# A change to a kernel

A Trainium2 kernel in raw Bass. Each change is traced through the code before it is run; then its result is given, and at the end why.

## The inputs

The reference program's inputs, by name, type and shape:

~~~text
x: float32 [128, 32, 512]
itok_B_0_15: int32 [128]
itok_B_3_7: int32 [128]
itok_B_2_6: int32 [128]
itok_B_0_7: int32 [128]
itok_B_2182_4065: int32 [128]
_lenS: int32 [128]
L0_cond_weights: float32 [16, 32, 32]
L1_cond_A: float32 [8, 512, 16]
L1_cond_B: float32 [8, 16, 512]
L2_cond_W_gate: float32 [1376, 512]
L2_cond_W_up: float32 [1376, 512]
L2_cond_W_down: float32 [512, 1376]
L2_cond_A_gate: float32 [1, 16, 16, 512]
L2_cond_B_gate: float32 [1, 16, 1376, 16]
L2_cond_A_up: float32 [1, 16, 16, 512]
L2_cond_B_up: float32 [1, 16, 1376, 16]
L2_cond_A_down: float32 [1, 16, 16, 1376]
L2_cond_B_down: float32 [1, 16, 512, 16]
L3_cond_W_sess: float32 [8, 32, 64]
L3_cond_b_sess: float32 [8, 64]
L3_cond_W2: float32 [64, 32]
L3_cond_b2: float32 [32]
~~~

## The kernel

This version passes the check below. Parts that the changes do not touch are left out, as marked.

~~~python
BATCH, CH, T = 128, 32, 512
P = 128
NBG = P // CH
G = BATCH // NBG
KH = T // P
F = 1376
FC = -(-F // P)
FLAST = F - (FC - 1) * P
RK = 16
NA1, NA2, NS = 8, 16, 8
HID = 64
BLOCKS = [(0, 512), (512, 512), (1024, F - 1024)]
BROW = 2 * F + T
AGU, AGD = 2 * KH * RK, FC * RK
FQ = 16
FP = F // FQ
def build(nc, bass, mybir, x, c0, c1, c2, c3, seqlen, chans, W0, A1, B1, Wg, Wu, Wd, Ag, Bg, Au, Bu,
          Ad, Bd, W3, b3, W2, b2, out):
    from contextlib import ExitStack
    F32, R32, I32, I16 = mybir.dt.float32, mybir.dt.float32r, mybir.dt.int32, mybir.dt.int16
    ALU, ACT = mybir.AluOpType, mybir.ActivationFunctionType
    ctx = ExitStack()
    with ctx:
        ctx.enter_context(nc.allow_non_contiguous_dma(reason="small tables, once"))
        def sb(name, shape, dt):
            return ctx.enter_context(nc.sbuf_tensor(name, shape, dt))
        def sem(name):
            return ctx.enter_context(nc.semaphore(name))
# ... lines 29 to 42 stand in the diff
        w0i = sb("w0i", [P, P], F32)
# ... lines 44 to 54 stand in the diff
        x2h, x2l = sb("x2h", [P, T], R32), sb("x2l", [P, T], R32)
# ... lines 56 to 76 stand in the diff
                n = 4
                for s in shape[1:]:
                    n *= s
# ... lines 80 to 83 left out
        st = at(at_w)
# ... lines 85 to 92 left out
        tab2 = st("tab2", [P, NA2, AGU + AGD], F32)
        tab1 = st("tab1", [P, NA1, KH * RK], F32)
        pbg = st("pbg", [FP, FQ, NA2, RK], F32)
# ... lines 96 to 101 stand in the diff
        pbd = st("pbd", [P, KH, NA2, RK], F32)
        pb1 = st("pb1", [P, KH, NA1, RK], F32)
        nwd = at(at_work)("nwd", [P, KH, F], F32)
# ... lines 105 to 107 left out
        scr_b2 = nc.dram_tensor("scr_b2", [NA2, 2, RK, BROW], F32, kind="Internal").ap()
        bank = [ctx.enter_context(nc.psum_tensor(f"bank{i}", [P, 512], F32)) for i in range(8)]
        GATE = [bank[0], bank[2], bank[0]]
# ... lines 111 to 130 stand in the diff
        s_dn = [sem(f"s_dn{j}") for j in range(3)]
# ... lines 132 to 138 stand in the diff
        s_atl = [sem(f"s_atl{j}") for j in range(3)]
        s_x3r, s_x3h, s_x3l = sem("s_x3r"), sem("s_x3h"), sem("s_x3l")
        s_gelu = [sem(f"s_gelu{j}") for j in range(2)]
        s_gh = [sem(f"s_gh{j}") for j in range(2)]
        s_gl = [sem(f"s_gl{j}") for j in range(2)]
        s_f1, s_f2, s_f3 = sem("s_f1"), sem("s_f2"), sem("s_f3")
        def seen(eng, s, count):
            if not (isinstance(count, int) and count == 0):
                eng.wait_ge(s, count)
        ring_src = {"bg1": (bg1, 0, 512), "bgd": (bgd, 0, 512)}
        for j, (f0, n) in enumerate(BLOCKS):
            ring_src[f"gate{j}"] = (bgu, f0, n)
# ... lines 151 to 166 stand in the diff
            return src[:, o:o + n], ringh[:, i, 0:n], ringl[:, i, 0:n]
        def ring_loaded(eng, u, g):
            if u == "bg1":
                eng.wait_ge(d_bg1, 64 * (g + 2))
            elif u == "bgd":
                eng.wait_ge(d_bgd, 64 * (g + 1))
            else:
                eng.wait_ge(d_bgu, 64 * (g + 1))
# ... lines 175 to 181 left out
        def weight_out(w, low):
            src = bank[w % 8]
            if w < 24:
                t, k, j = w // 12, (w % 12) // 3, w % 3
                f0, n = BLOCKS[j]
# ... lines 187 to 206 stand in the diff
        @block.sync
        def _(sp):
            for i, c in enumerate((c0, c1, c2, c3)):
                sp.dma_start(idx[i:i + 1, :], c.rearrange("(o b) -> o b", o=1)).then_inc(d_small, 16)
# ... lines 211 to 214 left out
            sp.dma_start(nbd[:], Bd[0].rearrange("a (p q) r -> p a (q r)", q=KH)).then_inc(d_bn, 16)
            sp.dma_start(nb1[:], A1.rearrange("a (p q) r -> p a (q r)", q=KH)).then_inc(d_bn, 16)
# ... lines 217 to 219 left out
            for dst, src in ((nwg, Wg), (nwu, Wu)):
                n = (FC - 1) * P
                sp.dma_start(dst[:, 0:FC - 1, :], src[0:n, :].rearrange("(c p) h -> p c h", p=P)).then_inc(d_wn, 16)
# ... lines 223 to 307 left out
            sp.wait_ge(d_out, 16 * G)
        @block.gpsimd
        def _(pool):
            nc.gpsimd.memset(w0raw[:], 0.0).then_inc(s_zero, 1)
            nc.gpsimd.memset(w3raw[:], 0.0).then_inc(s_zero, 1)
            nc.gpsimd.memset(w2raw[:], 0.0).then_inc(s_zero, 1)
            nc.gpsimd.iota(pidx[:, 0:1], pattern=[[0, 1]], base=0, channel_multiplier=1).then_inc(s_iota, 1)
            nc.gpsimd.iota(iota_t[:], pattern=[[1, T]], base=0, channel_multiplier=0).then_inc(s_iota, 1)
            nc.gpsimd.memset(ident[:], 0.0).then_inc(s_ident, 1)
# ... lines 317 to 327 stand in the diff
            pool.wait_ge(s_zero, 3)
            pool.wait_ge(s_ident, 2)
            def low(dst, src, high, s):
                nc.gpsimd.tensor_tensor(dst, src, f(high), ALU.subtract).then_inc(s, 1)
            def ring_low(u, g):
                ring_loaded(pool, u, g)
                pool.wait_ge(s_rh[u], ring_count(u, g))
                src, h, l = ring_views(u)
                low(l, src, h, s_rl[u])
# ... lines 337 to 339 left out
            def w0_low(n):
                pool.wait_ge(d_w0, 64 * (n + 1))
                seen(pool, s_w0l, n)
                nc.gpsimd.tensor_tensor(w0i[:], w0raw[:], ident[:], ALU.add).then_inc(s_w0i, 1)
# ... lines 344 to 346 left out
            def gathered_low(dst, raw, s_high, s_low, n):
                pool.wait_ge(s_high, n + 1)
                high, lo = parts(dst)
                nc.gpsimd.tensor_tensor(lo, raw[:].rearrange("p b (k r) -> p k b r", r=RK), f(high),
                                        ALU.subtract).then_inc(s_low, 1)
# ... lines 352 to 354 left out
            ring_low("bg1", -1)
            gathered_low(agu, agur, s_aguh, s_agul, 0)
            def step(g, prev, nxt):
# ... lines 358 to 365 stand in the diff
                    gathered_low(ag1, ag1r, s_ag1h, s_ag1l, g + 1)
                ring_low("gate2", g)
                ring_low("up2", g)
# ... lines 369 to 374 left out
        def _(act):
            act.wait_ge(s_zero, 3)
            for half in range(2):
                q = slice(HID * half, HID * half + HID)
                act.dma_start(w2raw[q, HID + CH * half:HID + CH * half + CH], W2).then_inc(d_small, 16)
                act.dma_start(b3t[q, :], b3.rearrange("a h -> h a")).then_inc(d_small, 16)
# ... lines 381 to 386 left out
            for u in range(11):
# ... lines 388 to 392 left out
                elif u < 5:
                    which, s = (u - 1) // 2, (u - 1) % 2
                    dst = tab2[:, 8 * s:8 * s + 8, which * KH * RK:(which + 1) * KH * RK]
                    last = nc.scalar.copy(dst.rearrange("p a (k r) -> p k a r", r=RK),
                                          src[:].rearrange("p (k a r) -> p k a r", k=KH, r=RK))
                else:
# ... lines 399 to 402 left out
                    last = nc.scalar.copy(dst.rearrange("p a (k r) -> p k a r", r=RK),
                                          src[:, 0:full * P].rearrange("p (k a r) -> p k a r", k=full, r=RK))
                    if j == 2:
                        c = FC - 1
# ... lines 407 to 412 stand in the diff
                if w == 0:
# ... lines 414 to 421 stand in the diff
                ring_loaded(act, u, g)
                ring_free(act, u, g)
                src, h, _ = ring_views(u)
                copy(h, src, s_rh[u])
# ... lines 426 to 435 left out
                copy(w0h[:], w0i[:], s_w0h)
            def gathered_high(dst, raw, d, used, s, n):
                act.wait_ge(d, 64 * (n + 1))
# ... lines 439 to 470 stand in the diff
                act.wait_ge(s_tr[j], g + 1)
                if j == 2:
                    act.wait_ge(s_dn[0], g + 1)
# ... lines 474 to 481 left out
            def gelu(half, g):
                act.wait_ge(s_h[half], g + 1)
                seen(act, s_f3, g)
                nc.scalar.activation(graw[:, half, :], HB[half][:], ACT.Gelu,
                                     bias=cols[:, 2 + half:3 + half]).then_inc(s_gelu[half], 1)
            def gelu_high(half, g):
                act.wait_ge(s_gelu[half], g + 1)
# ... lines 489 to 495 left out
            def last_layer_b(g):
                act.wait_ge(s_o, g + 1)
                act.wait_ge(s_gl[0], g + 1)
                nc.scalar.activation(graw[:, 0, :], M[:], ACT.Identity, bias=b2col[:, 0:1]).then_inc(s_f1, 1)
            def w3_high(g):
                act.wait_ge(d_w3, 64 * (g + 1))
# ... lines 502 to 547 stand in the diff
        def _(dve):
            chain = [0]
            def link(ins):
                chain[0] += 1
                ins.then_inc(s_chain, 1)
                dve.wait_ge(s_chain, chain[0])
            link(nc.vector.memset(tab2[FLAST:P, :, AGU + AGD - RK:AGU + AGD], 0.0))
            link(nc.vector.memset(mask[:], 0.0))
            for b in range(NBG):
                q = slice(CH * b, CH * b + CH)
# ... lines 558 to 570 stand in the diff
                dve.wait_ge(s_tb, u + 1)
                src = bank[u % 4]
                if u < 16:
                    t, s, q = u // 8, (u // 4) % 2, u % 4
                    dst = rows2[:, s, t * F:(t + 1) * F].rearrange("p (m q i) -> p q i m", q=4, i=4)[:, q]
                    last = nc.vector.tensor_copy(dst, src[:, 0:4 * FP].rearrange("p (i m) -> p i m", i=4))
                elif u < 18:
                    dst = rows2[:, u - 16, 2 * F:BROW].rearrange("p (m i) -> p i m", i=KH)
                    last = nc.vector.tensor_copy(dst, src[:].rearrange("p (i m) -> p i m", i=KH))
                else:
                    last = nc.vector.tensor_copy(rows1[:].rearrange("p (m i) -> p i m", i=KH),
                                                 src[:].rearrange("p (i m) -> p i m", i=KH))
                last.then_inc(s_eb, 1)
            dve.wait_ge(d_small, 16 * 15)
# ... lines 585 to 589 left out
            for half in range(2):
                q = slice(HID * half, HID * half + HID)
                which = bci[q, :].rearrange("p (g s b) -> p b g s", s=2, b=2)[:, half]
                for a in range(NS):
                    dst = btmp[q] if a else meta[q, :, 2:4]
                    link(nc.vector.tensor_scalar(dst, which, float(a), b3t[q, a:a + 1], ALU.is_equal, ALU.mult))
# ... lines 596 to 667 stand in the diff
                    nc.vector.tensor_tensor(atl[:, 0, 0:2 * P], TP[:, 0:2 * P], f(ath[:, 0, 0:2 * P]), ALU.subtract)
                    low(atl[0:FLAST, 0, 2 * P:3 * P], TP[0:FLAST, 2 * P:3 * P], ath[0:FLAST, 0, 2 * P:3 * P], s_atl[j])
                else:
                    low(atl[:, j, :], TP[:], ath[:, j, :], s_atl[j])
# ... lines 672 to 675 left out
            def finish(g):
                dve.wait_ge(s_f1, g + 1)
                nc.vector.scalar_tensor_tensor(out=graw[:, 1, :], in0=iota_t[:], scalar=cols[:, 1:2], in1=graw[:, 0, :],
                                               op0=ALU.is_lt, op1=ALU.mult).then_inc(s_f2, 1)
                dve.wait_ge(s_f2, g + 1)
                nc.vector.tensor_tensor(x3raw[:], x3raw[:], graw[:, 1, :], ALU.add).then_inc(s_f3, 1)
            def next_cols(g):
# ... lines 683 to 689 stand in the diff
                mul(1, g)
                act_low(0, g)
# ... lines 692 to 722 stand in the diff
        def _(pe):
            pe.wait_ge(s_ident, 2)
            def tr(dst, src, n):
                return nc.tensor.transpose(dst, src, ident[0:n, 0:n])
            def b_unit(u):
                if u == 0:
                    pe.wait_ge(s_perm, 4)
# ... lines 730 to 732 left out
                for i in range(4):
                    if u < 16:
                        t, s, q = u // 8, (u // 4) % 2, u % 4
                        src = (pbg, pbu)[t][:, 4 * q + i, 8 * s:8 * s + 8, :].rearrange("p a r -> p (a r)")
                        last = tr(dst[:, i * FP:(i + 1) * FP], src, FP)
# ... lines 738 to 765 left out
            for w in range(35):
# ... lines 767 to 771 left out
                if w < 24:
                    t, k, j = w // 12, (w % 12) // 3, w % 3
                    for c in range(4 * j, min(FC, 4 * j + 4)):
                        m = min(P, F - c * P)
                        o = (c - 4 * j) * P
                        last = tr(dst[:, o:o + m], (nwg, nwu)[t][0:m, c, k * P:(k + 1) * P], m)
                else:
                    c = w - 24
                    m = min(P, F - c * P)
                    for k in range(KH):
                        last = tr(dst[0:m, k * P:(k + 1) * P], nwd[:, k, c * P:c * P + m], P)
                last.then_inc(s_tw, 1)
            def passes(dst, sh, sl, mh, ml, first, last_):
# ... lines 785 to 850 stand in the diff
                    pe.wait_ge(s_atl[j - 1], g + 1)
                else:
# ... lines 853 to 887 stand in the diff
                for half in range(2):
                    passes(HB[half][:], chunk(w3h, half), chunk(w3l, half), xsh[:], xsl[:], True, True) \
                        .then_inc(s_h[half], 1)
            def layer3_b(g):
                for half in range(2):
                    pe.wait_ge(s_gl[half], g + 1)
                    o = HID * (1 - half)
                    last = passes(M[:], w2h[:, o:o + P], w2l[:, o:o + P], gh[:, half, :], gl[:, half, :], half == 0, half == 1)
# ... lines 896 to 938 stand in the diff
        "L0_cond_weights", "L1_cond_A", "L1_cond_B", "L2_cond_W_gate", "L2_cond_W_up", "L2_cond_W_down",
        "L2_cond_A_gate", "L2_cond_B_gate", "L2_cond_A_up", "L2_cond_B_up", "L2_cond_A_down",
        "L2_cond_B_down", "L3_cond_W_sess", "L3_cond_b_sess", "L3_cond_W2", "L3_cond_b2"]
def kernel(**inputs):
# ... lines 943 to 949 left out
    for name in _INS:
        a = _np.ascontiguousarray(inputs[name])
        arrays[f"in_{name}_dram"] = a
        args.append(nc.dram_tensor(f"in_{name}_dram", a.shape, _mybir.dt.from_np(a.dtype), kind="ExternalInput").ap())
# ... lines 954 to 957 left out
~~~

## The check

Each version is built for the chip and then run in the instruction-level simulator with its race detector on. The run must end, and the outputs must be finite and agree with the reference within bounds. A version can fail by a data race, a semaphore race, a deadlock, NaN or inf, wrong values, a read of memory that it has not written, or a refusal by the build. The simulator fills memory that was never written with NaN and refuses most reads of bytes that still belong to an earlier tile.

## Change 1, to the kernel above

~~~diff
--- before.py
+++ after.py
@@ -29,14 +29,13 @@
         def f(ap):
             return ap.bitcast(F32)
         ident = sb("ident", [P, P], F32)
-        ident_r = sb("ident_r", [P, P], R32)
         mask = sb("mask", [P, P], F32)
-        both = sb("both", [P, P], F32)
         pidx = sb("pidx", [P, 4], I32)
         colf = sb("colf", [P, 4], F32)
         iota_t = sb("iota_t", [P, T], I16)
         meta = sb("meta", [P, G, 4], F32)
         cols = sb("cols", [P, 4], F32)
+        scrap = sb("scrap", [P, 1], F32)
         b2col = sb("b2col", [P, 1], F32)
         idx = sb("idx", [4, BATCH], I32)
         w0raw = sb("w0raw", [P, P], F32)
@@ -44,11 +43,10 @@
         w0h, w0l = sb("w0h", [P, P], R32), sb("w0l", [P, P], R32)
         w3raw = sb("w3raw", [P, NBG * HID], F32)
         w3h, w3l = sb("w3h", [P, NBG * HID], R32), sb("w3l", [P, NBG * HID], R32)
-        w2raw = sb("w2raw", [P, 192], F32)
         w2h, w2l = sb("w2h", [P, 192], R32), sb("w2l", [P, 192], R32)
         at_w = nc.sbuf_base
         wguh, wgul = (sb(n, [P, KH, 2 * F], R32) for n in ("wguh", "wgul"))
-        wdh, wdl = (sb(n, [P, FC, T], R32) for n in ("wdh", "wdl"))
+        wdh, wdl = sb("wdh", [P, FC, T + P], R32), sb("wdl", [P, FC, T], R32)
         at_work = nc.sbuf_base
         xraw = sb("xraw", [P, T], F32)
         xsh, xsl = sb("xsh", [P, T], R32), sb("xsl", [P, T], R32)
@@ -56,21 +54,24 @@
         x3raw = sb("x3raw", [P, T], F32)
         ag1r, ag1 = sb("ag1r", [P, NBG, KH * RK], F32), sb("ag1", [P, KH, P], R32)
         agur, agu = sb("agur", [P, NBG, AGU], F32), sb("agu", [P, 2 * KH, P], R32)
-        agdr, agd = sb("agdr", [P, NBG, AGD], F32), sb("agd", [P, FC, P], R32)
+        agdr, agd = sb("agdr", [P, NBG, AGD], F32), wdh[:, :, T:T + P]
         bg1 = sb("bg1", [P, T], F32)
         bgu = sb("bgu", [P, 2 * F], F32)
         bgd = sb("bgd", [P, T], F32)
         ringh, ringl = (sb(n, [P, 2, 512], R32) for n in ("ringh", "ringl"))
-        tma, tmb = sb("tma", [P, P], F32), sb("tmb", [P, P], F32)
-        tm = {"t1": tma, "td": tmb, "tg": tma, "tu": tmb}
-        tms = sb("tms", [P, P], F32)
-        hh = sb("hh", [P, P], R32)
-        ts = {c: sb(f"ts_{c}", [P, P], R32) for c in ("t1", "tg", "tu", "td")}
-        sil, act_ = sb("sil", [P, 512], F32), sb("act_", [P, 512], F32)
+        tm = sb("tm", [P, 2 * P], F32)
+        tsum_x, tsum_gu = sb("tsum_x", [P, P], F32), sb("tsum_gu", [P, 2 * P], F32)
+        tsum = {"t1": tsum_x, "td": tsum_x, "gu": tsum_gu}
+        hh, tms = sb("hh", [P, 2 * P], R32), sb("tms", [P, 2 * P], F32)
+        ts_x, ts_gu = sb("ts_x", [P, P], R32), sb("ts_gu", [P, 2 * P], R32)
+        ts = {"t1": ts_x, "td": ts_x, "gu": ts_gu}
+        sil = sb("sil", [P, 512], F32)
         ath, atl = (sb(n, [P, 2, 512], R32) for n in ("ath", "atl"))
+        x2row = sb("x2row", [P, T], F32)
         graw = sb("graw", [P, 2, T], F32)
         gh, gl = (sb(n, [P, 2, T], R32) for n in ("gh", "gl"))
         x1h, x1l = gh[:, 1, :], gl[:, 1, :]
+        x1row = graw[:, 1, :]
         def at(place):
             here = [place]
             def alloc(name, shape, dt):
@@ -96,6 +97,7 @@
         bci, bcc, bcs = (st(n, [P, BATCH], I32) for n in ("bci", "bcc", "bcs"))
         b3t = st("b3t", [P, NS], F32)
         btmp = st("btmp", [P, G, 2], F32)
+        w2raw = st("w2raw", [P, 192], F32)
         st = at(at_work)
         nwg, nwu = (st(n, [P, FC, T], F32) for n in ("nwg", "nwu"))
         pbu = st("pbu", [FP, FQ, NA2, RK], F32)
@@ -111,20 +113,25 @@
         UP = [bank[1], bank[3], bank[1]]
         X, TP, D, M = bank[4], bank[5], bank[6], bank[7]
         HB = [D, TP]
+        R, C = bank[2], bank[3]
+        HALF = T // 2
+        COEF = {"t1": C[:, 0:P], "td": M[:, HALF:HALF + P], "gu": C[:, 0:2 * P]}
+        TURNED = {"t1": C[:, P:2 * P], "td": TP[:, 0:P], "gu": C[:, 2 * P:4 * P]}
         d_small, d_bn, d_an, d_wn = sem("d_small"), sem("d_bn"), sem("d_an"), sem("d_wn")
         d_scr = sem("d_scr")
         d_x, d_w0, d_ag1, d_bg1, d_agu = (sem(f"d_{n}") for n in ("x", "w0", "ag1", "bg1", "agu"))
         d_bgu, d_agd, d_bgd, d_w3, d_out = (sem(f"d_{n}") for n in ("bgu", "agd", "bgd", "w3", "out"))
         s_zero, s_iota, s_ident, s_chain, s_const = (sem(f"s_{n}") for n in ("zero", "iota", "ident", "chain", "const"))
         s_tb, s_eb, s_ta, s_ea, s_tw, s_wh, s_wl = (sem(f"s_{n}") for n in ("tb", "eb", "ta", "ea", "tw", "wh", "wl"))
-        s_w2h, s_perm, s_two = sem("s_w2h"), sem("s_perm"), sem("s_two")
+        s_w2h, s_perm = sem("s_w2h"), sem("s_perm")
         s_xh, s_xl, s_w0i, s_w0h, s_w0l = (sem(f"s_{n}") for n in ("xh", "xl", "w0i", "w0h", "w0l"))
         s_ag1h, s_ag1l, s_aguh, s_agul, s_agdh, s_agdl = (sem(f"s_{n}") for n in ("ag1h", "ag1l", "aguh", "agul", "agdh", "agdl"))
         s_w3h, s_w3l, s_meta = sem("s_w3h"), sem("s_w3l"), sem("s_meta")
-        RING = ["gate0", "up0", "gate1", "up1", "gate2", "up2", "bg1", "bgd"]
+        RING = ["bgd", "gate0", "up0", "gate1", "up1", "gate2", "up2", "bg1"]
         s_rh = {u: sem(f"s_rh_{u}") for u in RING}
         s_rl = {u: sem(f"s_rl_{u}") for u in RING}
-        s_l0, s_l1a, s_l1b, s_ag, s_au = (sem(f"s_{n}") for n in ("l0", "l1a", "l1b", "ag", "au"))
+        s_l0, s_l1a, s_l1b, s_ga = (sem(f"s_{n}") for n in ("l0", "l1a", "l1b", "ga"))
+        s_x1r, s_tx1, s_x2r, s_tx2, s_pre = (sem(f"s_{n}") for n in ("x1r", "tx1", "x2r", "tx2", "pre"))
         s_gate = [sem(f"s_gate{j}") for j in range(3)]
         s_up = [sem(f"s_up{j}") for j in range(3)]
         s_tr = [sem(f"s_tr{j}") for j in range(3)]
@@ -132,7 +139,8 @@
         s_ad, s_x3, s_o = sem("s_ad"), sem("s_x3"), sem("s_o")
         s_h = [sem(f"s_h{j}") for j in range(2)]
         s_x1h, s_x1l, s_x2h, s_x2l = (sem(f"s_{n}") for n in ("x1h", "x1l", "x2h", "x2l"))
-        s_tm, s_sum, s_hh, s_tms, s_ts = ({c: sem(f"s_{n}_{c}") for c in ts} for n in ("tm", "sum", "hh", "tms", "ts"))
+        s_tm, s_sum, s_tt, s_hh, s_tms, s_ts = ({c: sem(f"s_{n}_{c}") for c in ts}
+                                                for n in ("tm", "sum", "tt", "hh", "tms", "ts"))
         s_sil = [sem(f"s_sil{j}") for j in range(3)]
         s_mul = [sem(f"s_mul{j}") for j in range(3)]
         s_ath = [sem(f"s_ath{j}") for j in range(3)]
@@ -151,16 +159,17 @@
             ring_src[f"up{j}"] = (bgu, F + f0, n)
         def ring_free(eng, u, g):
             i = RING.index(u)
-            if u == "gate0":
+            if u == "bgd":
+                eng.wait_ge(s_up[2], g + 1)
+            elif u == "gate0":
                 eng.wait_ge(s_l1b, g + 1)
             elif u == "up0":
                 seen(eng, s_x3, g)
             elif u == "bg1":
                 seen(eng, s_gate[2], g + 1)
-            elif u == "bgd":
-                eng.wait_ge(s_up[2], g + 1)
             else:
-                eng.wait_ge((s_gate, s_up)[i % 2][i // 2 - 1], g + 1)
+                j = int(u[-1])
+                eng.wait_ge((s_gate if u.startswith("gate") else s_up)[j - 1], g + 1)
         def ring_views(u):
             src, o, n = ring_src[u]
             i = RING.index(u) % 2
@@ -187,20 +196,17 @@
                 return (wguh, wgul)[low][:, k, t * F + f0:t * F + f0 + n], src[:, 0:n]
             c = w - 24
             n = P if c < FC - 1 else FLAST
-            return (wdh, wdl)[low][0:n, c, :], src[0:n, :]
+            return (wdh, wdl)[low][0:n, c, 0:T], src[0:n, :]
         def parts(split):
             v = split[:].rearrange("p k (b c r) -> p c k b r", b=NBG, c=2)
             return v[:, 0], v[:, 1]
-        SUM = {"t1": GATE[1], "td": M, "tg": GATE[1], "tu": UP[1]}
         def stack_before(eng, c, n, alone=False):
             if c == "t1":
-                seen(eng, s_ts["tu"], n)
+                seen(eng, s_ts["gu"], n)
             elif c == "td":
-                eng.wait_ge(s_ts["tu"], n + 1) if alone else eng.wait_ge(s_ts["t1"], n + 2)
-            elif c == "tg":
+                eng.wait_ge(s_ts["gu"], n + 1) if alone else eng.wait_ge(s_ts["t1"], n + 2)
+            else:
                 eng.wait_ge(s_ts["t1"], 1) if alone else eng.wait_ge(s_ts["td"], n)
-            else:
-                eng.wait_ge(s_ts["tg"], n + 1)
         x_rows = x.rearrange("b c t -> (b c) t")
         out_rows = out.rearrange("b c t -> (b c) t")
         block = ctx.enter_context(nc.Block())
@@ -317,11 +323,6 @@
             pool.wait_ge(s_ident, 1)
             nc.gpsimd.affine_select(out=ident[:], in_=ident[:], compare_op=ALU.not_equal, fill=1.0, base=0,
                                     pattern=[[-1, P]], channel_multiplier=1).then_inc(s_ident, 1)
-            nc.gpsimd.memset(both[:], 0.0).then_inc(s_two, 1)
-            for i, shift in enumerate((0, RK, -RK)):
-                pool.wait_ge(s_two, i + 1)
-                nc.gpsimd.affine_select(out=both[:], in_=both[:], compare_op=ALU.not_equal, fill=1.0, base=shift,
-                                        pattern=[[-1, P]], channel_multiplier=1).then_inc(s_two, 1)
             pool.wait_ge(d_bn, 96)
             nc.gpsimd.tensor_copy(pbd[:].rearrange("p q a r -> p a q r"), nbd[:].rearrange("p a (q r) -> p a q r", r=RK)).then_inc(s_perm, 1)
             nc.gpsimd.tensor_copy(pb1[:].rearrange("p q a r -> p a q r"), nb1[:].rearrange("p a (q r) -> p a q r", r=RK)).then_inc(s_perm, 1)
@@ -358,8 +359,8 @@
                 ring_low("gate0", g)
                 ring_low("up0", g)
                 ring_low("gate1", g)
+                ring_low("up1", g)
                 gathered_low(agd, agdr, s_agdh, s_agdl, g)
-                ring_low("up1", g)
                 if nxt:
                     x_low(g + 1)
                     w0_low(g + 1)
@@ -407,6 +408,8 @@
                         last = nc.scalar.copy(tab2[0:FLAST, 8 * s:8 * s + 8, AGU + c * RK:AGU + (c + 1) * RK],
                                               src[0:FLAST, 2 * P:3 * P].rearrange("p (a r) -> p a r", r=RK))
                 last.then_inc(s_ea, 1)
+            act.wait_ge(d_small, 16 * 15)
+            nc.scalar.copy(w2h[:], w2raw[:]).then_inc(s_w2h, 1)
             act.wait_ge(d_scr, 128)
             for w in range(35):
                 act.wait_ge(s_tw, w + 1)
@@ -414,8 +417,6 @@
                     act.wait_ge(s_const, 1)
                 dst, src = weight_out(w, 0)
                 nc.scalar.copy(dst, src).then_inc(s_wh, 1)
-            act.wait_ge(d_small, 16 * 15)
-            nc.scalar.copy(w2h[:], w2raw[:]).then_inc(s_w2h, 1)
             def copy(dst, src, s):
                 nc.scalar.activation(dst, src, ACT.Copy).then_inc(s, 1)
             def ring_high(u, g):
@@ -439,32 +440,32 @@
                 seen(act, used, n)
                 copy(parts(dst)[0], raw[:].rearrange("p b (k r) -> p k b r", r=RK), s)
             def stack_high(c, k, alone=False):
-                act.wait_ge(s_sum[c], k + 1)
+                act.wait_ge(s_tt[c], k + 1)
                 stack_before(act, c, k, alone)
-                copy(hh[:], SUM[c][:, P:2 * P], s_hh[c])
-            def prepare_high(n):
-                act.wait_ge(s_l0, n + 1)
-                seen(act, s_l1a, n)
+                n = ts[c].shape[1]
+                copy(hh[:, 0:n], TURNED[c], s_hh[c])
+            def x1_high(n):
+                act.wait_ge(s_tx1, n + 1)
                 copy(x1h, X[:], s_x1h)
+            def x2_high(n):
+                act.wait_ge(s_tx2, n + 1)
+                copy(x2h[:], X[:], s_x2h)
             x_high(0)
             w0_high(0)
             gathered_high(ag1, ag1r, d_ag1, s_l1a, s_ag1h, 0)
             ring_loaded(act, "bg1", -1)
             _src, _h, _ = ring_views("bg1")
             copy(_h, _src, s_rh["bg1"])
-            gathered_high(agu, agur, d_agu, s_au, s_aguh, 0)
-            prepare_high(0)
+            gathered_high(agu, agur, d_agu, s_ga, s_aguh, 0)
+            x1_high(0)
             stack_high("t1", 0)
-            act.wait_ge(s_l1b, 1)
-            copy(x2h[:], X[:], s_x2h)
-            stack_high("tg", 0, True)
-            stack_high("tu", 0)
+            x2_high(0)
             def silu(j, g):
                 act.wait_ge(s_gate[j], g + 1)
                 if j:
-                    act.wait_ge(s_mul[j - 1], g + 1)
-                else:
-                    seen(act, s_mul[2], g)
+                    act.wait_ge(s_tr[j - 1], g + 1)
+                else:
+                    seen(act, s_tr[2], g)
                 n = BLOCKS[j][1]
                 nc.scalar.activation(sil[:, 0:n], GATE[j][:, 0:n], ACT.Silu).then_inc(s_sil[j], 1)
             def act_high(j, g):
@@ -502,46 +503,50 @@
                 act.wait_ge(s_meta, g + 1)
                 seen(act, s_h[1], g)
                 nc.scalar.activation(w3h[:], w3raw[:], ACT.Copy, scale=cols[:, 0:1]).then_inc(s_w3h, 1)
+            def x3_high(g, last):
+                act.wait_ge(s_x3r, g + 1)
+                act.wait_ge(s_l0, g + 1 if last else g + 2)
+                copy(xsh[:], x3raw[:], s_x3h)
             def step(g, prev, nxt):
                 ring_high("gate0", g)
+                stack_high("gu", g, not prev)
                 ring_high("up0", g)
+                if prev:
+                    x3_high(g - 1, False)
                 silu(0, g)
                 ring_high("gate1", g)
-                gathered_high(agd, agdr, d_agd, s_ad, s_agdh, g)
+                ring_high("up1", g)
                 if prev:
                     last_layer_a(g - 1)
-                ring_high("up1", g)
+                    nc.scalar.activation(scrap[:], colf[:, 0:1], ACT.Silu)
+                gathered_high(agd, agdr, d_agd, s_ad, s_agdh, g)
                 if nxt:
                     x_high(g + 1)
                     w0_high(g + 1)
                     gathered_high(ag1, ag1r, d_ag1, s_l1a, s_ag1h, g + 1)
-                silu(1, g)
                 ring_high("gate2", g)
                 ring_high("up2", g)
+                silu(1, g)
                 act_high(0, g)
                 if prev:
                     last_layer_b(g - 1)
                 silu(2, g)
                 if nxt:
                     ring_high("bg1", g)
-                    gathered_high(agu, agur, d_agu, s_au, s_aguh, g + 1)
-                    prepare_high(g + 1)
+                    gathered_high(agu, agur, d_agu, s_ga, s_aguh, g + 1)
                 act_high(1, g)
+                if nxt:
+                    x1_high(g + 1)
+                w3_high(g)
                 ring_high("bgd", g)
-                w3_high(g)
                 if nxt:
                     stack_high("t1", g + 1)
                 act_high(2, g)
                 if nxt:
-                    act.wait_ge(s_l1b, g + 2)
-                    copy(x2h[:], X[:], s_x2h)
+                    x2_high(g + 1)
                 stack_high("td", g, not nxt)
-                if nxt:
-                    stack_high("tg", g + 1)
-                    stack_high("tu", g + 1)
-                act.wait_ge(s_x3r, g + 1)
-                copy(xsh[:], x3raw[:], s_x3h)
             loop(act, step)
+            x3_high(G - 1, True)
             last_layer_a(G - 1)
             last_layer_b(G - 1)
         @block.vector
@@ -558,13 +563,10 @@
                 link(nc.vector.memset(mask[q, q], 1.0))
             dve.wait_ge(s_iota, 2)
             dve.wait_ge(s_ident, 2)
-            link(nc.vector.tensor_copy(ident_r[:], ident[:]))
             link(nc.vector.tensor_scalar(pidx[:, 1:2], pidx[:, 0:1], CH - 1, None, ALU.bitwise_and))
             link(nc.vector.tensor_scalar(pidx[:, 2:3], pidx[:, 0:1], 4, 1, ALU.logical_shift_right, ALU.bitwise_and))
             link(nc.vector.tensor_copy(colf[:, 0:2], pidx[:, 1:3]))
             link(nc.vector.tensor_scalar(colf[:, 2:3], colf[:, 1:2], -2.0, 1.0, ALU.mult, ALU.add))
-            dve.wait_ge(s_two, 4)
-            link(nc.vector.tensor_tensor(both[:], both[:], mask[:], ALU.mult))
             dve.wait_ge(d_bn, 96)
             nc.vector.tensor_copy(pbg[:].rearrange("p q a r -> p a q r"), nbg[:].rearrange("p a (q r) -> p a q r", r=RK)).then_inc(s_perm, 1)
             for u in range(19):
@@ -596,72 +598,87 @@
                     if a:
                         link(nc.vector.tensor_tensor(meta[q, :, 2:4], meta[q, :, 2:4], btmp[q], ALU.add))
             nc.vector.tensor_copy(cols[:], meta[:, 0, :]).then_inc(s_const, 1)
+            dve.wait_ge(s_w2h, 1)
+            link(nc.vector.tensor_tensor(w2l[:], w2raw[:], f(w2h[:]), ALU.subtract))
             for w in range(35):
                 dve.wait_ge(s_wh, w + 1)
                 dst, src = weight_out(w, 1)
                 high, _ = weight_out(w, 0)
                 nc.vector.tensor_tensor(dst, src, f(high), ALU.subtract).then_inc(s_wl, 1)
-            dve.wait_ge(s_w2h, 1)
-            link(nc.vector.tensor_tensor(w2l[:], w2raw[:], f(w2h[:]), ALU.subtract))
             def low(dst, src, high, s):
                 nc.vector.tensor_tensor(dst, src, f(high), ALU.subtract).then_inc(s, 1)
-            def masked(c, psum, scale, k):
-                nc.vector.scalar_tensor_tensor(out=tm[c][:], in0=psum, scalar=scale, in1=mask[:],
-                                               op0=ALU.mult, op1=ALU.mult).then_inc(s_tm[c], 1)
+            def add_parts(c, scale, k, product, before, count, free, times):
+                dve.wait_ge(product, k + 1)
+                seen(dve, s_sum[before], count)
+                n = ts[c].shape[1]
+                w = n // P
+                nc.vector.scalar_tensor_tensor(
+                    out=tm[:, 0:n].rearrange("p (w n) -> p w n", w=w), in0=COEF[c].rearrange("p (w n) -> p w n", w=w),
+                    scalar=scale, in1=mask[:].unsqueeze(1).broadcast_to([P, w, P]),
+                    op0=ALU.mult, op1=ALU.mult).then_inc(s_tm[c], 1)
+                dve.wait_ge(s_tm[c], k + 1)
+                seen(dve, s_tt[free], times)
+                v = tm[:, 0:n].rearrange("p (b c r) -> p b c r", c=2, r=RK)
+                q = [v[:, :, i:i + 1, :].broadcast_to([P, w * NBG, 2, RK]) for i in range(2)]
+                nc.vector.tensor_tensor(tsum[c][:].rearrange("p (b c r) -> p b c r", c=2, r=RK), q[0], q[1],
+                                        ALU.add).then_inc(s_sum[c], 1)
             def stack(c, k, alone=False):
                 dve.wait_ge(s_hh[c], k + 1)
                 stack_before(dve, c, k, alone)
-                nc.vector.tensor_scalar(tms[:], SUM[c][:, P:2 * P], colf[:, 1:2], None, ALU.mult).then_inc(s_tms[c], 1)
+                n = ts[c].shape[1]
+                nc.vector.tensor_scalar(tms[:, 0:n], TURNED[c], colf[:, 1:2], None, ALU.mult).then_inc(s_tms[c], 1)
                 dve.wait_ge(s_tms[c], k + 1)
-                nc.vector.scalar_tensor_tensor(out=ts[c][:], in0=f(hh[:]), scalar=colf[:, 2:3], in1=tms[:],
+                nc.vector.scalar_tensor_tensor(out=ts[c][:], in0=f(hh[:, 0:n]), scalar=colf[:, 2:3], in1=tms[:, 0:n],
                                                op0=ALU.mult, op1=ALU.add).then_inc(s_ts[c], 1)
-            def masked_t1(n):
-                dve.wait_ge(s_l1a, n + 1)
-                seen(dve, s_sum["tg"], n)
-                masked("t1", GATE[1][:, 0:P], 1.0, n)
+            def add_t1(n):
+                add_parts("t1", 1.0, n, s_l1a, "gu", n, "td", max(n - 1, 0) if isinstance(n, int) else n - 1)
             def stack_t1(n):
-                seen(dve, s_l1b, n)
+                if not (isinstance(n, int) and n < 2):
+                    dve.wait_ge(s_x3, n - 1)
                 stack("t1", n)
-            def masked_td(g):
-                dve.wait_ge(s_ad, g + 1)
-                dve.wait_ge(s_sum["tu"], g + 1)
-                masked("td", M[:, 0:P], 0.5, g)
-            def stack_td(g, alone):
-                seen(dve, s_x3, g)
-                stack("td", g, alone)
-            def masked_gu(n):
-                dve.wait_ge(s_ag, n + 1)
-                dve.wait_ge(s_sum["t1"], n + 1)
-                masked("tg", GATE[1][:, 0:P], 0.5, n)
-                dve.wait_ge(s_au, n + 1)
-                seen(dve, s_sum["td"], n)
-                masked("tu", UP[1][:, 0:P], 0.5, n)
-            def stack_gu(n, alone=False):
-                seen(dve, s_gate[2], n)
-                stack("tg", n, alone)
+            def add_td(g, last):
+                if last:
+                    add_parts("td", 0.5, g, s_ad, "gu", g + 1, "td", g)
+                else:
+                    add_parts("td", 0.5, g, s_ad, "t1", g + 2, "t1", g + 2)
+            def stack_td(g, last):
+                dve.wait_ge(s_l1b, g + 1 if last else g + 2)
+                stack("td", g, last)
+            def add_gu(n, first):
+                add_parts("gu", 0.5, n, s_ga, "t1" if first else "td", 1 if first else n, "gu", n)
+            def stack_gu(n, first):
                 seen(dve, s_up[2], n)
-                stack("tu", n)
+                stack("gu", n, first)
+            def x1_row(n):
+                dve.wait_ge(s_l0, n + 1)
+                if not (isinstance(n, int) and n < 2):
+                    dve.wait_ge(s_f3, n - 1)
+                nc.vector.tensor_copy(x1row, R[:]).then_inc(s_x1r, 1)
             def x1_low(n):
                 dve.wait_ge(s_x1h, n + 1)
                 low(x1l, X[:], x1h, s_x1l)
+            def x2_row(n):
+                dve.wait_ge(s_l1b, n + 1)
+                seen(dve, s_pre, n)
+                nc.vector.tensor_copy(x2row[:], R[:]).then_inc(s_x2r, 1)
             def x2_low(n):
                 dve.wait_ge(s_x2h, n + 1)
                 low(x2l[:], X[:], x2h[:], s_x2l)
+            def keep_x2(g):
+                seen(dve, d_out, g * 16)
+                nc.vector.tensor_copy(x3raw[:], x2row[:]).then_inc(s_pre, 1)
+            x1_row(0)
             x1_low(0)
-            masked_t1(0)
+            add_t1(0)
             stack_t1(0)
+            x2_row(0)
             x2_low(0)
-            masked_gu(0)
-            stack_gu(0, True)
+            add_gu(0, True)
             def mul(j, g):
                 dve.wait_ge(s_sil[j], g + 1)
                 dve.wait_ge(s_up[j], g + 1)
-                if j:
-                    dve.wait_ge(s_tr[j - 1], g + 1)
-                else:
-                    seen(dve, s_tr[2], g)
                 n = BLOCKS[j][1]
-                nc.vector.tensor_tensor(act_[:, 0:n], UP[j][:, 0:n], sil[:, 0:n], ALU.mult).then_inc(s_mul[j], 1)
+                nc.vector.tensor_tensor(sil[:, 0:n], UP[j][:, 0:n], sil[:, 0:n], ALU.mult).then_inc(s_mul[j], 1)
             def act_low(j, g):
                 dve.wait_ge(s_ath[j], g + 1)
                 if j == 2:
@@ -683,7 +700,17 @@
                 if isinstance(g, int) and g == 0:
                     dve.wait_ge(s_const, 1)
                 nc.vector.tensor_copy(cols[:], meta[:, bass.ds(g, 1), :].rearrange("p g c -> p (g c)")).then_inc(s_meta, 1)
+            def x3_row(g):
+                dve.wait_ge(s_x3, g + 1)
+                dve.wait_ge(s_pre, g + 1)
+                nc.vector.tensor_tensor(x3raw[:, 0:HALF], D[:, 0:HALF], x3raw[:, 0:HALF], ALU.add)
+                nc.vector.tensor_tensor(x3raw[:, HALF:T], M[:, 0:HALF], x3raw[:, HALF:T], ALU.add).then_inc(s_x3r, 1)
+                dve.wait_ge(s_x3h, g + 1)
+                low(xsl[:], x3raw[:], xsh[:], s_x3l)
             def step(g, prev, nxt):
+                stack_gu(g, not prev)
+                if prev:
+                    x3_row(g - 1)
                 mul(0, g)
                 if prev:
                     gelu_low(g - 1)
@@ -692,31 +719,29 @@
                 if prev:
                     finish(g - 1)
                 next_cols(g)
+                if nxt:
+                    x1_row(g + 1)
                 mul(2, g)
+                act_low(1, g)
                 if nxt:
                     x1_low(g + 1)
-                act_low(1, g)
-                if nxt:
-                    masked_t1(g + 1)
-                    stack_t1(g + 1)
                 dve.wait_ge(s_w3h, g + 1)
                 nc.vector.scalar_tensor_tensor(out=w3l[:], in0=w3raw[:], scalar=cols[:, 0:1], in1=f(w3h[:]),
                                                op0=ALU.mult, op1=ALU.subtract).then_inc(s_w3l, 1)
+                if nxt:
+                    add_t1(g + 1)
+                    stack_t1(g + 1)
                 act_low(2, g)
-                if nxt:
+                keep_x2(g)
+                if nxt:
+                    x2_row(g + 1)
                     x2_low(g + 1)
-                masked_td(g)
-                if nxt:
-                    masked_gu(g + 1)
+                add_td(g, not nxt)
+                if nxt:
+                    add_gu(g + 1, False)
                 stack_td(g, not nxt)
-                if nxt:
-                    stack_gu(g + 1)
-                dve.wait_ge(s_x3, g + 1)
-                seen(dve, d_out, 16 * g if isinstance(g, int) else g * 16)
-                nc.vector.tensor_copy(x3raw[:], D[:]).then_inc(s_x3r, 1)
-                dve.wait_ge(s_x3h, g + 1)
-                low(xsl[:], x3raw[:], xsh[:], s_x3l)
             loop(dve, step)
+            x3_row(G - 1)
             gelu_low(G - 1)
             finish(G - 1)
         @block.tensor
@@ -785,66 +810,64 @@
                 nc.tensor.matmul(dst, sh, mh, start=first, stop=False)
                 nc.tensor.matmul(dst, sl, mh, start=False, stop=False)
                 return nc.tensor.matmul(dst, sh, ml, start=False, stop=last_)
-            def rank_a(dst, split, k, h, l, first, last_):
-                n = h.shape[0]
-                nc.tensor.matmul(dst, split[0:n, k, :], h, start=first, stop=False)
-                return nc.tensor.matmul(dst, split[0:n, k, :], l, start=False, stop=last_)
-            def add_parts(c, k):
-                pe.wait_ge(s_tm[c], k + 1)
-                nc.tensor.matmul(SUM[c][:, P:2 * P], both[:], tm[c][:], start=True, stop=True).then_inc(s_sum[c], 1)
+            def turn(c, k):
+                pe.wait_ge(s_sum[c], k + 1)
+                for i in range(ts[c].shape[1] // P):
+                    last = tr(TURNED[c][:, i * P:(i + 1) * P], tsum[c][:, i * P:(i + 1) * P], P)
+                last.then_inc(s_tt[c], 1)
             def chunk(ap, k):
                 return ap[:, k * P:(k + 1) * P]
             def layer0(n):
                 pe.wait_ge(s_xl, n + 1)
                 pe.wait_ge(s_w0l, n + 1)
+                seen(pe, s_mul[1], n)
+                passes(R[:], w0h[:], w0l[:], xsh[:], xsl[:], True, True).then_inc(s_l0, 1)
+            def turn_x(src, ready, done, n):
+                pe.wait_ge(ready, n + 1)
+                for k in range(KH):
+                    last = tr(chunk(X, k), chunk(src, k), P)
+                last.then_inc(done, 1)
+            def turn_x1(n):
                 seen(pe, s_x2l, n)
-                for k in range(KH):
-                    last = passes(chunk(X, k), chunk(xsh, k), chunk(xsl, k), w0h[:], w0l[:], k == 0, k == KH - 1)
-                last.then_inc(s_l0, 1)
+                turn_x(x1row, s_x1r, s_tx1, n)
+            def turn_x2(n):
+                turn_x(x2row, s_x2r, s_tx2, n)
             def layer1_a(n):
                 pe.wait_ge(s_x1l, n + 1)
                 pe.wait_ge(s_ag1l, n + 1)
-                seen(pe, s_mul[1], n)
                 for k in range(KH):
-                    last = rank_a(GATE[1][:, 0:P], ag1, k, chunk(x1h, k), chunk(x1l, k), k == 0, k == KH - 1)
+                    nc.tensor.matmul(COEF["t1"], chunk(x1h, k), ag1[:, k, :], start=(k == 0), stop=False)
+                    last = nc.tensor.matmul(COEF["t1"], chunk(x1l, k), ag1[:, k, :], start=False, stop=(k == KH - 1))
                 last.then_inc(s_l1a, 1)
-            def rank_b(dst, stat, u, n, first, last_):
+            def rank_b(dst, stat, u, n, o=0, check=True):
                 i = RING.index(u) % 2
-                nc.tensor.matmul(dst, stat, ringh[:, i, 0:n], start=first, stop=False)
-                return nc.tensor.matmul(dst, stat, ringl[:, i, 0:n], start=False, stop=last_)
-            def layer1_b(n, g):
+                nc.tensor.matmul(dst, stat, ringh[:, i, o:o + n], start=False, stop=False, skip_group_check=not check)
+                return nc.tensor.matmul(dst, stat, ringl[:, i, o:o + n], start=False, stop=True, skip_group_check=not check)
+            def layer1_b(n):
                 pe.wait_ge(s_ts["t1"], n + 1)
                 pe.wait_ge(s_rl["bg1"], n + 1)
-                i = RING.index("bg1") % 2
-                for k in range(KH):
-                    for part in (ringh, ringl):
-                        last = nc.tensor.matmul(chunk(X, k), part[:, i, k * P:(k + 1) * P], ts["t1"][:],
-                                                start=False, stop=True, skip_group_check=True)
-                last.then_inc(s_l1b, 1)
+                rank_b(R[:], ts_x[:], "bg1", T, check=False).then_inc(s_l1b, 1)
             def rank_gu_a(n):
                 pe.wait_ge(s_x2l, n + 1)
                 pe.wait_ge(s_agul, n + 1)
-                for which, dst, s in ((0, GATE[1], s_ag), (1, UP[1], s_au)):
-                    for k in range(KH):
-                        last = rank_a(dst[:, 0:P], agu, which * KH + k, chunk(x2h, k), chunk(x2l, k), k == 0, k == KH - 1)
-                    last.then_inc(s, 1)
-            def gate_up(j, g):
+                for k in range(KH):
+                    both = agu[:].rearrange("p (w k) n -> p k w n", w=2)[:, k]
+                    nc.tensor.matmul(COEF["gu"], chunk(x2h, k), both, start=(k == 0), stop=False)
+                    last = nc.tensor.matmul(COEF["gu"], chunk(x2l, k), both, start=False, stop=(k == KH - 1))
+                last.then_inc(s_ga, 1)
+            def dense(which, j):
                 f0, n = BLOCKS[j]
-                if j == 0:
-                    seen(pe, s_mul[2], g)
-                elif j == 2:
-                    pe.wait_ge(s_mul[0], g + 1)
-                else:
-                    pe.wait_ge(s_ts["tu"], g + 1)
-                for which, dst, c, s in ((0, GATE[j], "tg", s_gate), (1, UP[j], "tu", s_up)):
-                    o = which * F + f0
-                    for k in range(KH):
-                        passes(dst[:, 0:n], chunk(x2h, k), chunk(x2l, k), wguh[:, k, o:o + n], wgul[:, k, o:o + n],
-                               k == 0, False)
-                    pe.wait_ge(s_ts[c], g + 1)
-                    u = ("gate", "up")[which] + str(j)
-                    pe.wait_ge(s_rl[u], g + 1)
-                    rank_b(dst[:, 0:n], ts[c][:], u, n, False, True).then_inc(s[j], 1)
+                dst, o = (GATE, UP)[which][j], which * F + f0
+                for k in range(KH):
+                    passes(dst[:, 0:n], chunk(x2h, k), chunk(x2l, k), wguh[:, k, o:o + n], wgul[:, k, o:o + n],
+                           k == 0, False)
+            def rank_gu_b(which, j, g):
+                n = BLOCKS[j][1]
+                pe.wait_ge(s_ts["gu"], g + 1)
+                u = ("gate", "up")[which] + str(j)
+                pe.wait_ge(s_rl[u], g + 1)
+                rank_b((GATE, UP)[which][j][:, 0:n], ts_gu[:, which * P:(which + 1) * P], u, n) \
+                    .then_inc((s_gate, s_up)[which][j], 1)
             def transpose_act(j, g):
                 pe.wait_ge(s_mul[j], g + 1)
                 if j:
@@ -853,35 +876,34 @@
                     seen(pe, s_gelu[1], g)
                 for i in range(-(-BLOCKS[j][1] // P)):
                     m = min(P, BLOCKS[j][1] - i * P)
-                    last = tr(TP[0:m, i * P:(i + 1) * P], act_[:, i * P:i * P + m], P)
+                    last = tr(TP[0:m, i * P:(i + 1) * P], sil[:, i * P:i * P + m], P)
                 last.then_inc(s_tr[j], 1)
-            def residual(g):
-                seen(pe, s_gelu[0], g)
-                for k in range(KH):
-                    nc.tensor.matmul(chunk(D, k), chunk(x2h, k), ident_r[:], start=(k == 0), stop=False)
-                    nc.tensor.matmul(chunk(D, k), chunk(x2l, k), ident_r[:], start=False, stop=False)
-            def down(j, g):
-                pe.wait_ge(s_atl[j], g + 1)
-                if j == 0:
+            def down(c, g):
+                j, i = c // 4, c % 4
+                if c == 0:
                     pe.wait_ge(s_agdl, g + 1)
+                    seen(pe, s_gelu[0], g)
                     seen(pe, s_f1, g)
-                slot = j % 2
-                pieces = []
-                for i in range(-(-BLOCKS[j][1] // P)):
-                    c = 4 * j + i
-                    m = min(P, F - c * P)
-                    pieces.append((c, m) + tuple(a[0:m, slot, i * P:(i + 1) * P] for a in (ath, atl)))
-                for c, m, h, l in pieces:
-                    last = rank_a(M[:, 0:P], agd, c, h, l, c == 0, c == FC - 1)
-                if j == 2:
+                if i == 0:
+                    pe.wait_ge(s_atl[j], g + 1)
+                m = min(P, F - c * P)
+                h, l = (a[0:m, j % 2, i * P:(i + 1) * P] for a in (ath, atl))
+                end = c == FC - 1
+                for stat in (h, l):
+                    nc.tensor.matmul(D[:, 0:HALF], stat, wdh[0:m, c, 0:HALF], start=(c == 0 and stat is h), stop=False)
+                    last = nc.tensor.matmul(M[:, 0:HALF + P], stat, wdh[0:m, c, HALF:T + P],
+                                            start=(c == 0 and stat is h), stop=(end and stat is l))
+                if end:
                     last.then_inc(s_ad, 1)
-                for c, m, h, l in pieces:
-                    last = passes(D[:], h, l, wdh[0:m, c, :], wdl[0:m, c, :], False, False)
-                last.then_inc(s_dn[j], 1)
+                nc.tensor.matmul(D[:, 0:HALF], h, wdl[0:m, c, 0:HALF], start=False, stop=end)
+                last = nc.tensor.matmul(M[:, 0:HALF], h, wdl[0:m, c, HALF:T], start=False, stop=end, skip_group_check=end)
+                if i == 3 or end:
+                    last.then_inc(s_dn[j], 1)
             def rank_down_b(g):
                 pe.wait_ge(s_ts["td"], g + 1)
                 pe.wait_ge(s_rl["bgd"], g + 1)
-                rank_b(D[:], ts["td"][:], "bgd", 512, False, True).then_inc(s_x3, 1)
+                rank_b(D[:, 0:HALF], ts_x[:], "bgd", HALF, 0, check=False)
+                rank_b(M[:, 0:HALF], ts_x[:], "bgd", HALF, HALF, check=False).then_inc(s_x3, 1)
             def layer3_a(g):
                 pe.wait_ge(s_x3l, g + 1)
                 pe.wait_ge(s_w3l, g + 1)
@@ -896,43 +918,57 @@
                 last.then_inc(s_o, 1)
             pe.wait_ge(s_wl, 35)
             layer0(0)
+            turn_x1(0)
             layer1_a(0)
-            add_parts("t1", 0)
-            layer1_b(0, -1)
+            turn("t1", 0)
+            layer1_b(0)
+            turn_x2(0)
             rank_gu_a(0)
-            add_parts("tg", 0)
-            add_parts("tu", 0)
             def step(g, prev, nxt):
-                gate_up(0, g)
+                seen(pe, s_mul[2], g)
+                dense(0, 0)
+                turn("gu", g)
+                if prev:
+                    rank_down_b(g - 1)
+                dense(1, 0)
+                rank_gu_b(0, 0, g)
+                rank_gu_b(1, 0, g)
                 if prev:
                     layer3_a(g - 1)
-                gate_up(1, g)
+                dense(0, 1)
+                rank_gu_b(0, 1, g)
+                dense(1, 1)
+                rank_gu_b(1, 1, g)
                 transpose_act(0, g)
                 if prev:
                     layer3_b(g - 1)
-                gate_up(2, g)
+                pe.wait_ge(s_mul[0], g + 1)
+                dense(0, 2)
+                rank_gu_b(0, 2, g)
                 if nxt:
                     layer0(g + 1)
                 transpose_act(1, g)
-                residual(g)
-                down(0, g)
-                if nxt:
-                    layer1_a(g + 1)
-                transpose_act(2, g)
-                if nxt:
-                    add_parts("t1", g + 1)
-                down(1, g)
-                if nxt:
-                    layer1_b(g + 1, g)
-                down(2, g)
+                dense(1, 2)
+                rank_gu_b(1, 2, g)
+                if nxt:
+                    turn_x1(g + 1)
+                for c in range(FC):
+                    down(c, g)
+                    if c == 1 and nxt:
+                        layer1_a(g + 1)
+                    if c == 3 and nxt:
+                        turn("t1", g + 1)
+                    if c == 3:
+                        transpose_act(2, g)
+                    if c == 5 and nxt:
+                        layer1_b(g + 1)
+                    if c == 7 and nxt:
+                        turn_x2(g + 1)
                 if nxt:
                     rank_gu_a(g + 1)
-                add_parts("td", g)
-                if nxt:
-                    add_parts("tg", g + 1)
-                    add_parts("tu", g + 1)
-                rank_down_b(g)
+                turn("td", g)
             loop(pe, step)
+            rank_down_b(G - 1)
             layer3_a(G - 1)
             layer3_b(G - 1)
 _INS = ["x", "itok_B_0_15", "itok_B_3_7", "itok_B_2_6", "itok_B_0_7", "itok_B_2182_4065", "_lenS",
~~~

### Trace

**Step 1. The hunks in order.**
- SBUF: `ident_r`, `both`, `act_` go. `scrap`, `x2row`, `tsum_*`, wider `tm`/`hh`/`tms` arrive. `wdh` becomes [P, FC, T+P] and `agd` is its last 128 columns. `x1row` is `graw[:, 1, :]`. `w2raw` moves to staging at `at_w`.
- PSUM: `R` is bank 2, `C` bank 3. `COEF["td"]` is `M[:, 256:384]` (bank 7), `TURNED["td"]` is `TP[:, 0:128]` (bank 5).
- Semaphores: `s_two`, `s_ag`, `s_au` go. `s_ga`, `s_tt`, `s_x1r`, `s_tx1`, `s_x2r`, `s_tx2`, `s_pre` arrive. `RING` starts with `bgd`.
- Pool: `both` goes, `up1` precedes `agd`. ACT: `w2h` moves up, new `x1_high`, `x2_high`, `x3_high`, and a Silu into `scrap`.
- DVE: `add_parts`, row copies, `keep_x2`, `x3_row`, in-place `mul`. PE: layer 0 in row form, `turn`, `down` per chunk over D and M, a new order.

**Step 2. Space.** Before: constants about 11572 B, weights 133120, work 81920, so 226612. After: weights 88064 + 28160 + 22528 = 138752, work 78336, constants 9784, so 226872. That is 260 B more, apart from padding, and below 229376 (224 KiB). The passing total is already above 208 KiB, so that reserve does not bind here. No refusal is seen.

**Step 3. Can `w2raw` be overwritten before DVE forms `w2l`?** ACT starts weight units after `s_const`, which DVE increments before `w2l`. The printed staging tiles in front of `w2raw` take 19456 + 2048 + 16384 + 1536 + 32 + 256 = 39712 B, so it begins at 39712 or later. Units 0 to 7 write `wguh` up to 2·11008 + 4096 = 26112 B, and units up to 11 reach 38528. Later units reuse a bank that DVE must have read, which follows `w2l` in DVE order; PE's wait for that is in left-out lines. Nothing printed overlaps.

**Step 4. Is the algebra kept?** Layer 0 gives w0ᵀx in R, and `turn_x` transposes it to X. `COEF` holds rows by (b, c, r); `add_parts` masks, then adds the high and low columns into both positions, and `turn` gives the matrix that `both` gave before. With colf = 0, `ts` is the high part; with colf = 1 it is T − hh. The values agree. The residual now comes through `keep_x2` and the two adds in `x3_row`.

**Step 5. Row buffers.** Is `x1row` free? `x1_row(g+1)` follows `finish(g-1)` and waits `s_f3` ≥ g. The next gelu(1, g) waits `s_h`, which PE raises after `turn_x1(g+1)`; the Trainium skill's tensor-engine page has matmuls completing in program order. For `x2row`, `x2_row(n)` waits `s_pre` ≥ n and `s_l1b` ≥ n+1, which follows `turn_x2(n-1)`. For `x3raw`, `keep_x2(g)` waits `d_out` ≥ 16g. All three are held.

**Step 6. Ring slots.** Slot 0 takes bgd, up0, up1, up2; slot 1 takes gate0, gate1, gate2, bg1. bgd waits `s_up[2]`, up0 waits `s_x3` ≥ g, up1 waits `s_up[0]`, gate0 waits `s_l1b`. Each names the last reader of its slot.

**Step 7. Shared `tm`, `tsum_x`, `ts_x`, `hh`.** At g = 5: t1(6) waits gu sum 6 and `s_tt["td"]` ≥ 5; td(5) waits t1 sum 7 − 0 = 7 and `s_tt["t1"]` ≥ 7. t1(6) is the seventh, so both are met. gu(6) waits td sum 6. `stack_t1(6)` waits `s_x3` ≥ 5, the read by `rank_down_b(4)`. `stack_td(5)` waits `s_l1b` ≥ 7. At the last step td waits gu sum g+1 and `s_l1b` ≥ g+1. Every reuse is covered.

**Step 8. Does a cycle appear?** In step g, PE reaches `turn("gu")` with the sum ready from the previous step. `rank_down_b(g-1)` needs `s_ts["td"]` and bgd, both earlier. `layer3_a(g-1)` needs `x3_row`, which needs `x3_high(g-1)`, placed after up0 on ACT; up0 needs `s_x3` only. silu(1) needs `s_tr[0]`, and PE issues that before `dense(0, 2)`. `layer0(g+1)` needs `s_mul[1]`, and `x1_row` comes after mul(1). At c = 7 `turn_x2` needs `x2_row`, behind act_low(2), which needs `s_dn[0]` from c = 3 and `s_tr[2]`. At c = 8 `s_atl[2]` is reachable. No cycle is found.

**Step 9. PSUM banks other than M.** R: `layer0(g+1)` waits `s_mul[1]`, and DVE reads R before `s_ts["t1"]` lets `layer1_b` write. C: `turn` waits `s_sum`, and ACT's `hh` copy ends before DVE reads (`s_hh`). `dense(1, 1)` follows `s_ts["gu"]`. TP: `turn("td")` follows `s_atl[2]`; `layer3_a` follows `s_x3l`. These banks have one user at a time.

**Step 10. Bank 7 around `s_ad`.** At c = 10, `end` is true. PE issues, for stat = l, `last = nc.tensor.matmul(M[:, 0:HALF + P], ...)`, then `last.then_inc(s_ad, 1)`. After it come
`nc.tensor.matmul(D[:, 0:HALF], h, wdl[0:m, c, 0:HALF], ...)` and
`last = nc.tensor.matmul(M[:, 0:HALF], h, wdl[0:m, c, HALF:T], ..., skip_group_check=end)`.
The second writes bank 7, and only `s_dn[2]` marks its end.

What does DVE wait for? `add_td` calls `add_parts("td", 0.5, g, s_ad, ...)`: `dve.wait_ge(product, k + 1)` is `s_ad` ≥ g+1, then the t1 sum, met long before. It reads `COEF["td"]`, `M[:, 256:384]`, also bank 7. It does not wait for `s_dn[2]`.

Do earlier DVE items delay it? `x2_row` needs `s_l1b` (c = 5) and `x2_low` needs `turn_x2` (c = 7). Nothing there waits past `s_ad`, so DVE may read as soon as `s_ad` rises, with the D and M products still ahead on PE. The bytes differ, columns 0 to 255 against 256 to 383, but the bank and the partitions are the same. The Trainium skill's PSUM page says a TensorE write and a VectorE read of one bank × quadrant collide, disjoint columns included, and asks for ordering by bank.

In the replaced `down`, `s_ad` stood on M's last write; what followed there went to D alone. The new split moved half of the down output into M and left `s_ad` before the last one.

**Step 11. Remaining places.** `x3_row`'s first add has no increment, but it precedes the second on the same in-order engine. The M write in `rank_down_b` waits `s_ts["td"]`, so it follows the read. The Silu into `scrap` is harmless. The 3-D moving operand in `rank_gu_a` has 2·128 elements for 256 columns.

**Step 12. Weighing.** Space, algebra, buffer reuse and liveness hold. The one open place is `M[:, 0:HALF]` at c = 10 against DVE's read of `COEF["td"]`, unordered in every step, the first included. The forecast is a PSUM bank conflict reported as a race. The doubt is whether the detector judges by bank or by bytes.

Verdict before the run: it fails with a data race (chance of passing: 30 in 100).

### Result

The version failed with a data race.

~~~text
PsumBankConflict: PSUM bank conflict (core 0): DVE READ(bank7) and the earlier PE WRITE(bank7) both use PSUM bank 7, partitions 0-31, and nothing orders them: the earlier instruction is PE instruction #465 and engine DVE is only synchronized with PE instructions through #463.
Prior Instruction I-3043 :  PE Matmult out=[dt.float32@bank7_set:[[512, 128], [1, 256]]] in=[dt.float32r@wdl_set+5376:[[5632, 96], [1, 256]], dt.float32r@ath_set+256:[[1024, 96], [1, 128]]] start_tensor_calc=False stop_tensor_calc=True tile_size=(128, 128) tile_position=(0, 0)  update:S[s_dn2]++1
Current Instruction I-2292 : DVE TensorScalarPtr wait:S[s_sum_t1]>=2 out=[dt.float32@tm_set:[[256, 128], [1, 128]]] in=[dt.float32@bank7_set+256:[[512, 128], [1, 128]], 0.5, dt.float32@mask_set:[[128, 128], [1, 128]]] op0=AluOpType.mult reverse0=False op1=AluOpType.mult reverse1=False apply_transpose=False is_tensor_scalar_addr=False is_scalar_tensor_tensor=True is_tensor_tensor_scan=False negate_second_output=False  update:S[s_tm_td]++1
~~~

## Trying a fix

Step 10 found this fault. The prior PE matmul #465 reads `wdl_set+5376`, which is 10·512 + 256: the c = 10 product into M, bank 7. DVE's current instruction is `add_td(0)`, synchronized only through #463, which carries `s_ad`. A repair can put `s_ad` on M's last write.

~~~diff
--- before.py
+++ after.py
@@ -894,8 +894,8 @@
                     last = nc.tensor.matmul(M[:, 0:HALF + P], stat, wdh[0:m, c, HALF:T + P],
                                             start=(c == 0 and stat is h), stop=(end and stat is l))
+                last = nc.tensor.matmul(M[:, 0:HALF], h, wdl[0:m, c, HALF:T], start=False, stop=end, skip_group_check=end)
                 if end:
                     last.then_inc(s_ad, 1)
-                nc.tensor.matmul(D[:, 0:HALF], h, wdl[0:m, c, 0:HALF], start=False, stop=end)
-                last = nc.tensor.matmul(M[:, 0:HALF], h, wdl[0:m, c, HALF:T], start=False, stop=end, skip_group_check=end)
+                last = nc.tensor.matmul(D[:, 0:HALF], h, wdl[0:m, c, 0:HALF], start=False, stop=end)
                 if i == 3 or end:
                     last.then_inc(s_dn[j], 1)
~~~

With M's product first, `s_ad` covers every write to bank 7 before `COEF["td"]` is read; only the D product, bank 6, follows. `s_dn[j]` then sits on the D product, the last reader of its `ath` columns, and each semaphore keeps its count. M and D are separate banks, so swapping them changes no sum. No space is added. The other shared banks recount as ordered; the remaining risk is a second fault that the first hid, perhaps in left-out lines. Chance of passing: 85 in 100.

The patched version passed the check.

The run confirms that `s_ad` on M's last product orders the read of `COEF["td"]`; the patched version was not run on a chip. The patch is a cure. It makes the read of M wait for the last M product and keeps the split. "only the D product, bank 6, follows" holds inside `down`: `rank_gu_a(g + 1)` also follows, in bank 3.

## Why change 1 failed

The deciding rule, from the Trainium skill's PSUM page and the message alike, goes by bank × quadrant, not by bytes. The kernel before the change kept `D` whole, so nothing followed `s_ad` into M before the read. A chip would be harmed if the two overlap: the page reports `PSUM_COLLISION` and wrong read data even at disjoint columns. That is not run here.

The trace in hindsight. The forecast before the run of the change was right, by the real cause, and step 10 decided it.

One side claim is false. Step 8: "up0 needs `s_x3` only"; `ring_high` first calls `ring_loaded`, which waits `d_bgu` at 64·(g+1). No cycle follows from that on the printed lines. The recounted sums hold: 226612, 226872, 39712, 26112, 38528.

Step 3 rested partly on left-out waits. The result settles the doubt of step 12: the detector judges by bank, since columns 0 to 255 and 256 to 383 share no byte. The patched version passed, so the check found no second fault behind the first.

To carry over. When an output is split so that part of it moves into a PSUM bank holding another product, check that each write to that bank, in the quadrants that another engine reads, is ordered before or after the read, whichever columns it covers. A semaphore on the last write to the columns read does not order a later write to the same bank and quadrants.
